# A change to a kernel

A Trainium2 kernel in raw Bass. Each change is traced through the code before it is run; then its result is given, and at the end why.

## The inputs

The reference program's inputs, by name, type and shape:

~~~text
L0_attn_x: float32 [4, 1024, 256]
L0_attn_wq: float32 [256, 256]
L0_attn_wk: float32 [256, 256]
L0_attn_wv: float32 [256, 256]
L0_attn_wo: float32 [256, 256]
L0_ffn_router_w: float32 [256, 8]
L0_ffn_router_b: float32 [8]
L0_ffn_w1: float32 [8, 256, 1024]
L0_ffn_b1: float32 [8, 1024]
L0_ffn_w2: float32 [8, 1024, 256]
L0_ffn_b2: float32 [8, 256]
L0_c: float32 [4, 256]
L0_wmod: float32 [256, 1536]
~~~

## The kernel

This version passes the check below. Parts that the changes do not touch are left out, as marked.

~~~python
from contextlib import ExitStack
import concourse.bass as bass
from concourse import mybir
ALU = mybir.AluOpType
ACT = mybir.ActivationFunctionType
AX = mybir.AxisListType
F32 = mybir.dt.float32
BF16 = mybir.dt.bfloat16
I32 = mybir.dt.int32
U32 = mybir.dt.uint32
P = 128
B, T, D = 4, 1024, 256
N = B * T
NT = T // P
NTALL = N // P
KD = D // P
NH, HD = 16, 16
HG = 4
NG = NH // HG
TOPK = 64
E, DFF, CAP = 8, 1024, 512
# ... lines 22 to 27 left out
def build_kernel(nc, x, wq, wk, wv, wo, router_w, router_b, w1, b1, w2, b2, c, wmod, out):
    with ExitStack() as ctx:
        def sb(name, shape, dt=F32):
            return ctx.enter_context(nc.sbuf_tensor(name, shape, dt))
        def sem(name):
            return ctx.enter_context(nc.semaphore(name))
# ... lines 34 to 36 left out
        ps = ctx.enter_context(nc.psum_tensor("ps", [P, 8, 512], F32))
# ... lines 38 to 49 left out
        bit_u = sb("bit_u", [P, 15, 3], U32)
        bit_f = sb("bit_f", [P, 15])
# ... lines 52 to 70 left out
        s_const, s_cload, s_mload, s_wload = sem("s_const"), sem("s_cload"), sem("s_mload"), [sem(f"s_wload{i}") for i in range(3)]
        s_ld, s_tab, s_mload2 = sem("s_ld"), sem("s_tab"), sem("s_mload2")
# ... lines 73 to 76 left out
        def sf(name, shape, dt=F32):
            return fst.enter_context(nc.sbuf_tensor(name, shape, dt))
# ... lines 79 to 87 left out
        y_mx = sf("y_mx", [P, 2, NT, 3 * NH])
        y_cnt = sf("y_cnt", [P, NT])
        y_ext = sf("y_ext", [P, 3])
# ... lines 91 to 99 stand in the diff
        qk = sf("qk", [P, NT, 2 * NH, HD])
        vv = sf("vv", [P, 2, NT, NH, HD + 1])
        k_st = sf("k_st", [P, 2, NT, HG, 2, HD])
        q_st = sf("q_st", [P, 2, NT, HG, 2, HD])
        o_tok = sf("o_tok", [P, NT, NH, HD])
        RUN = 256
        mx = sf("mx", [P, RUN])
        qm = sf("qm", [P, 2, RUN], BF16)
        k_far = sf("k_far", [P, T], BF16)
        k_max = sf("k_max", [P, 1])
        k_max1 = sf("k_max1", [P, 1])
        over = sf("over", [P, P], BF16)
        k_not = sf("k_not", [P, T], BF16)
        minus1 = sf("minus1", [P, 1], BF16)
        left = sf("left", [P, T], BF16)
        kd = sf("kd", [P, 2, T])
        ks = sf("ks", [P, 2, P])
        qx = sf("qx", [P, 2, T])
        uq = sf("uq", [P, T], BF16)
        q_has = sf("q_has", [P, P], BF16)
        z_rank = sf("z_rank", [P, P])
        wk_r = sf("wk_r", [P, P], BF16)
# ... lines 122 to 157 left out
        FAR = 2.0 ** 60
        f_const, f_ones, f_tri = sem("f_const"), sem("f_ones"), sem("f_tri")
        f_x, f_xr, f_xfree = (sem(n) for n in ("f_x", "f_xr", "f_xfree"))
        f_var, f_rstd, f_xhat, f_hT, f_yev, f_one, f_keep = (sem(n) for n in (
            "f_var", "f_rstd", "f_xhat", "f_hT", "f_yev", "f_one", "f_keep"))
        f_full = [sem(f"f_full{i}") for i in range(3)]
        f_free = [sem(f"f_free{i}") for i in range(3)]
        f_mfull, f_mfree, f_stage = sem("f_mfull"), sem("f_mfree"), sem("f_stage")
        f_kp, f_cnr, f_uq, f_wk, f_pv, f_O, f_osb = (sem(n) for n in (
# ... lines 167 to 172 stand in the diff
        f_x0 = [sem("f_x0_0"), sem("f_x0_1")]
        f_cexp, f_wt, f_n0 = sem("f_cexp"), sem("f_wt"), sem("f_n0")
        f_pr, f_out, f_var2, f_rstd2 = (sem(n) for n in ("f_pr", "f_out", "f_var2", "f_rstd2"))
# ... lines 176 to 182 left out
        ring_at, m_at, pv_at = {}, {}, {}
# ... lines 184 to 191 left out
        def free_of(u):
            return f_free[ring_at[u] % 3], ring_at[u] // 3 + 1
        def heads(g):
            return slice(HG * g, HG * g + HG)
# ... lines 196 to 199 left out
        LAST = B - 1
# ... lines 201 to 210 left out
        with nc.Block() as blk:
            @blk.tensor
            def _(pe):
# ... lines 214 to 217 left out
                def m_begin(k):
                    i = m_at[k] = len(m_at)
                    if i:
                        pe.wait_ge(f_mfree, i)
                def m_drained(k):
                    pe.wait_ge(f_mfree, m_at[k] + 1)
# ... lines 224 to 241 left out
                def other_mod():
                    u = ("MT",)
                    begin(u)
                    pe.wait_ge(s_mload2, 16)
                    mod_cols(buf(u)[:, 0, :], 2, 6).then_inc(full_of(u)[0], 1)
                def mod_as_rows():
                    u = ("MR",)
                    begin(u)
                    for bank, lo, n in ((0, 3 * D, 2 * D), (1, 5 * D, D)):
                        for k in range(KD):
                            m = pe.matmul(buf(u)[0:B, bank, 0:n], c_t[:, k, :], wmod_sb[:, k, lo:lo + n],
                                          start=k == 0, stop=k == KD - 1)
                    m.then_inc(full_of(u)[0], 1)
# ... lines 255 to 284 left out
                def rows(kind, n):
                    k = (kind, n)
                    m_begin(k)
                    half = int(kind[1])
                    pe.wait_ge(f_stage, staged(kind, n))
                    src = k_st if kind[0] == "K" else q_st
                    for q in range(4):
                        m = pe.transpose(ps[:, 7, q * P:(q + 1) * P], src[:, n % 2, 4 * half + q].rearrange("p h s d -> p (h s d)"),
                                         ident[:, :])
                    m.then_inc(f_mfull, 1)
                def zero_rank(n):
                    m_begin(("G", n))
                    pe.wait_ge(f_cnr, n + 1)
                    o = ps[:, 7, 0:P]
                    pe.matmul(o, partner[:, :], left[:, 0:P], start=True, stop=False)
                    pe.matmul(o, kinds[:, :], k_not[:, 0:P], start=False, stop=False)
                    pe.matmul(o, identb[:, :], back[:, :], start=False, stop=True).then_inc(f_mfull, 1)
                def own_key(n):
                    m_begin(("D", n))
                    pe.wait_ge(f_kp, n + 1 if n == 0 else n + 2)
# ... lines 305 to 307 left out
                def lost(n):
                    m_begin(("W", n))
                    pe.wait_ge(f_uq, n + 1 if n == 0 else n + 2)
# ... lines 311 to 313 left out
                        m = pe.matmul(o, k_opp[:, h, :], q_has[:, :], start=False, stop=True)
                    m.then_inc(f_mfull, 1)
                def scores(gi, u):
# ... lines 317 to 325 stand in the diff
                    for i, t0, w in UNITS[u]:
                        run = max(min(RUN - t0, w), 0)
                        last = (i, t0, w) == UNITS[u][-1]
                        for h in range(HG):
                            r = slice(32 * h, 32 * h + 32)
                            o = buf(("S", gi, u, h // 2))[:, h % 2, lo:lo + w]
                            key = ks[r, par, :] if i == 0 else kd[r, par, P * i:P * i + P]
                            m = pe.matmul(o, key, qx[r, par, t0:t0 + w], start=True, stop=not run)
                            if h % 2 and last and not run:
                                m.then_inc(full_of(("S", gi, u, h // 2))[0], 1)
                        for h in range(HG * (run > 0)):
                            r = slice(32 * h, 32 * h + 32)
                            o = buf(("S", gi, u, h // 2))[:, h % 2, lo:lo + run]
                            m = pe.matmul(o, over[r, :], qm[r, par, t0:t0 + run], start=False, stop=True)
                            if h % 2 and last:
                                m.then_inc(full_of(("S", gi, u, h // 2))[0], 1)
                        lo += w
                def chosen(gi, c, a):
                    u = ("Z", gi, c, a)
# ... lines 345 to 350 stand in the diff
                        m = pe.matmul(buf(u)[:, h % 2, :], wk_r[r, :], uq[r, 512 * c:512 * c + 512], start=True, stop=c == 1)
                    if c == 0:
                        for h in (2 * a, 2 * a + 1):
                            m = pe.matmul(buf(u)[:, h % 2, 0:P], take[:, :], neg_in[:, h, :], start=False, stop=True)
                    m.then_inc(full_of(u)[0], 1)
                def values(gi, u, i, c, lo, t0, w, first=False):
                    o = t0 - 512 * c
                    for h in range(HG):
                        m = pe.matmul(ps[32 * h:32 * h + HD + 1, 6, o:o + w], vv[:, (gi // NG) % 2, i, HG * (gi % NG) + h, :],
                                      p_of(gi, u)[:, h, lo:lo + w], start=first, stop=False, skip_group_check=True)
                    return m
                def pv(gi, u):
# ... lines 363 to 365 left out
                    else:
                        for a in range(2):
                            pe.wait_ge(*free_of(("Z", gi, c, a) if u in FIRST else ("S", gi, u, a)))
                    if gi == 0 and u == 0:
                        pe.wait_ge(f_n0, 1)
# ... lines 371 to 420 left out
                def project_o(b, half):
                    u = ("P", b, half)
                    begin(u)
                    pe.wait_ge(*free_of(("OT", b, half)))
# ... lines 425 to 438 left out
                def logits(b, hs):
                    m_begin(("L", b, hs))
                    for half in hs:
                        pe.wait_ge(*free_of(("HT", b, half)))
                    w, lo = P * len(hs), 512 * hs[0]
                    for k in range(KD):
                        for j in range(4):
                            m = pe.matmul(ps[32 * j:32 * j + 32, 7, 0:w], rw_sb[:, k, :], o_t[:, k, lo + w * j:lo + w * j + w],
# ... lines 447 to 461 left out
                turn_w(0)
                turn_w(1)
                project(0, 0)
# ... lines 465 to 478 stand in the diff
                    more, pre, post = n < GA, b + 1 < B, b > 0
# ... lines 480 to 485 stand in the diff
                    if g == 0 and post:
# ... lines 487 to 493 stand in the diff
                    if tiles:
                        project(b + 1, t0)
                    if gi:
                        pv(gi - 1, 8)
                    scores(gi, 2)
                    chosen(gi, 0, 1)
                    if more:
                        rows("K1", n)
                    pv(gi, 0)
                    scores(gi, 3)
# ... lines 504 to 508 left out
                    scores(gi, 4)
# ... lines 510 to 578 left out
            def _(sp):
# ... lines 580 to 622 left out
                for half in range(2):
                    ts = slice(4 * half, 4 * half + 4)
                    sp.wait_ge(f_x2, LAST + half + 1)
                    sp.dma_start(out_v[LAST][:, ts], xr[:, ts, 0:D]).then_inc(f_outl[half], 16)
                for half in range(2):
                    ts = slice(4 * half, 4 * half + 4)
                    sp.wait_ge(f_pr, LAST + half + 1)
                    sp.dma_start(h_v[LAST][:, ts], xr[:, ts, :]).then_inc(f_hout, 16)
# ... lines 631 to 635 left out
            def _(pool):
                def first_rstd(b, half):
                    ts = slice(4 * half, 4 * half + 4)
# ... lines 639 to 641 left out
                def second_rstd(b, hs):
                    ts = slice(4 * hs[0], 4 * hs[-1] + 4)
# ... lines 644 to 646 left out
                def stage(n):
                    b, g = divmod(n, NG)
                    if n >= 2:
                        pool.wait_ge(f_mfull, m_at["Q1", n - 2] + 1)
                    else:
                        pool.wait_ge(f_stage, 4)
                    for dst, lo in ((k_st, NH), (q_st, 0)):
                        for s in range(2):
                            m = pool.tensor_copy(dst[:, n % 2, :, :, s, :], qk[:, :, lo + HG * g:lo + HG * g + HG, :])
                        m.then_inc(f_stage, 1)
                def tri(gi, u):
                    for a in range(2):
                        pool.wait_ge(*free_of(("Z", gi, 0, a) if u == 1 else ("S", gi, u, a)))
                    lo = 0
                    for i, t0, w in UNITS[u]:
                        if t0 == P * i:
                            p = p_of(gi, u)[:, :, lo:lo + P]
                            m = pool.affine_select(p, p, [[0, HG], [1, P]], ALU.is_ge, 0.0, base=0, channel_multiplier=-1)
                        lo += w
                    m.then_inc(f_tri, 1)
                def keep(b, t):
                    pool.wait_ge(f_one, NT * b + t + 1)
# ... lines 669 to 675 stand in the diff
                pool.memset(ident[:, :], 0.0)
                pool.memset(half_neg[:, :], -0.5)
                pool.memset(rw_sb[:, :, :], 0.0)
# ... lines 679 to 683 left out
                pool.iota(first_of[:, :], [[-1, HD]], base=HD, channel_multiplier=0,
# ... lines 685 to 702 left out
                pool.memset(vv[:, :, :, :, HD:HD + 1], 1.0)
# ... lines 704 to 712 left out
                for h in range(HG):
                    lo = 32 * h
                    pool.affine_select(part_r[:, lo + HD:lo + 32], part_r[:, lo + HD:lo + 32], [[-1, HD]],
                                       ALU.not_equal, 1.0, base=-lo, channel_multiplier=1)
                    pool.affine_select(part_r[:, lo:lo + HD], part_r[:, lo:lo + HD], [[-1, HD]],
                                       ALU.not_equal, 1.0, base=-lo - HD, channel_multiplier=1)
                pool.drain().then_inc(f_const, 1)
# ... lines 720 to 729 stand in the diff
                    tiles = pre and g in (1, 2)
                    t0 = 4 * (g - 1)
                    if gi == 0:
# ... lines 733 to 751 left out
                        keep(b + 1, t0 + 3)
                    if g == 2 and pre:
                        stage(gi + 2)
# ... lines 755 to 760 stand in the diff
                for hs in halves(LAST):
                    second_rstd(LAST, hs)
                pool.wait_ge(f_flag, 1)
                general["POOL"] = pool.value_load(bad_f[0:1, 0:1])
            @blk.scalar
            def _(act):
                def take_w(i):
                    act.wait_ge(*full_of(("WT", i)))
                    for w in ((0, 1), (2,))[i]:
                        act.activation(w_t[:, :, w * D:(w + 1) * D],
                                       buf(("WT", i))[:, w % 2, :].rearrange("p (k d) -> p k d", k=KD), ACT.Copy).then_inc(f_wt, 1)
                    act.drain().then_inc(free_of(("WT", i))[0], 1)
                def take_mod_cols():
                    act.wait_ge(*full_of(("MT",)))
                    act.activation(mod_t[:, 2:6, :, :], buf(("MT",))[:, 0, 0:4 * KD * B].rearrange(
                        "p (j k b) -> p j k b", j=4, k=KD), ACT.Copy).then_inc(free_of(("MT",))[0], 1)
                def take_mod_rows():
                    act.wait_ge(*full_of(("MR",)))
# ... lines 779 to 800 stand in the diff
                    if kind == "K0":
                        act.activation(ks[:, n % 2, :], ps[:, 7, 0:P], ACT.Identity, scale=sgn[:, :])
                    out_r = kd[:, n % 2, lo:lo + 512] if kind[0] == "K" else qx[:, n % 2, lo:lo + 512]
                    act.activation(out_r, ps[:, 7, :], ACT.Relu, scale=sgn[:, :]).then_inc(f_mfree, 1)
                def exps(gi, u):
# ... lines 806 to 808 left out
                    for a in range(2):
                        w = ("S", gi, u, a)
                        act.wait_ge(*full_of(w))
                        act.activation(p_of(gi, u)[:, 2 * a:2 * a + 2, :], buf(w), ACT.Exp, scale=0.25).then_inc(free_of(w)[0], 1)
                def out_bank(gi, c):
                    i = 2 * gi + c
                    act.wait_ge(f_O, i + 1)
                    if i:
                        act.wait_ge(f_mfull, m_at["O", (i - 1) // 2, (i - 1) % 2] + 1)
                    act.activation(o_sb[:, :], ps[:, 6, :], ACT.Copy).then_inc(f_osb, 1)
                def evict_t(kind, b, half):
                    u = (kind, b, half)
                    act.wait_ge(*full_of(u))
                    act.activation(o_t[:, :, 512 * half:512 * half + 512], buf(u), ACT.Copy).then_inc(free_of(u)[0], 1)
                def take_logits(b, hs):
                    act.wait_ge(f_mfull, m_at["L", b, hs] + 1)
                    w = P * len(hs)
                    act.activation(lt[:, 0:w], ps[:, 7, 0:w], ACT.Copy).then_inc(f_mfree, 1)
                    act.drain().then_inc(f_lt, 1)
                def router_exp(b, hs):
                    ts = slice(4 * hs[0], 4 * hs[-1] + 4)
                    act.wait_ge(f_lm, b + 1 + (b == LAST) * hs[-1])
                    act.activation(logit[:, ts, :], logit[:, ts, :], ACT.Exp).then_inc(f_lexp, 1)
                act.wait_ge(s_cload, 16)
                act.activation(c_sig, c_sb, ACT.Exp, scale=-1.0)
                act.drain().then_inc(f_cexp, 1)
                take_w(0)
                take_w(1)
# ... lines 837 to 851 stand in the diff
                    more, pre, post = n < GA, b + 1 < B, b > 0
# ... lines 853 to 861 stand in the diff
                        evict_y(b + 1, t0)
                    if gi:
                        out_bank(gi - 1, 1)
                    exps(gi, 2)
                    if more:
                        rows("K1", n)
# ... lines 868 to 872 left out
                    if more:
                        rows("Q0", n)
# ... lines 875 to 906 left out
                general["ACT"] = act.value_load(bad_f[0:1, 0:1])
                router_exp(LAST, (1,))
            @blk.vector
# ... lines 910 to 927 stand in the diff
                    dve.drain().then_inc(f_ones, 1)
                def router_constants():
                    dve.tensor_reduce(e_of_q[:, :], ident[:, :].rearrange("p (a e) -> p e a", e=E), AX.X, ALU.add)
# ... lines 931 to 934 left out
                def silu():
# ... lines 936 to 938 left out
                    dve.reciprocal(c_sig, c_sig)
                    dve.drain()
                    dve.tensor_tensor(c_sig, c_sig, c_sb, ALU.mult).then_inc(f_csig, 1)
                def take_c():
                    m_full(("C",))
                    dve.tensor_copy(c_t[:, :, :], ps[:, 7, 0:KD * B].rearrange("p (k b) -> p k b", k=KD)).then_inc(f_mfree, 1)
                    dve.drain().then_inc(f_ct, 1)
                def take_first_mod():
                    m_full(("M01",))
                    n = KD * B
                    dve.tensor_copy(mod_t[:, 0, :, :].rearrange("p k b -> p (k b)"), ps[:, 7, 0:n])
                    dve.tensor_scalar(mod_t[:, 1, :, :].rearrange("p k b -> p (k b)"), ps[:, 7, n:2 * n], 1.0, None,
                                      ALU.add).then_inc(f_mfree, 1)
# ... lines 952 to 965 left out
                    dve.tensor_scalar(mod_rows[:, D:2 * D], mod_rows[:, D:2 * D], 1.0, None, ALU.add)
                    dve.drain().then_inc(f_mod, 1)
                def first_half_keys():
# ... lines 969 to 1013 stand in the diff
                    if b:
                        dve.wait_ge(f_x, 16 * (2 * (b - 1) + half + 1))
                    else:
                        dve.wait_ge(f_x0[half], 16)
                    ts = slice(4 * half, 4 * half + 4)
# ... lines 1019 to 1024 left out
                    dve.tensor_scalar(var_e[:, ts], mv[:, ts, 1], EPS, None, ALU.add).then_inc(f_var, 1)
                def normalize(b, half):
                    dve.wait_ge(f_rstd, 2 * b + half + 1)
                    for t in range(4 * half, 4 * half + 4):
                        dve.tensor_scalar(x_in[:, t % 4, :], x_in[:, t % 4, :] if b else xr[:, t, 0:D], mv[:, t, 0:1], rstd[:, t:t + 1],
                                          ALU.subtract, ALU.mult).then_inc(f_xhat, 1)
                def modulate(b, half):
                    u = ("T", b, half)
# ... lines 1033 to 1039 left out
                    dve.drain().then_inc(free_of(u)[0], 1)
                    dve.nop().then_inc(f_hT, 1)
                    dve.nop().then_inc(f_xfree, 1)
# ... lines 1043 to 1053 stand in the diff
                    dve.drain()
                    dve.tensor_reduce(y_ext[:, 0:1], y_mx[:, b % 2, :, 0:2 * NH], AX.XY, ALU.max)
                    dve.tensor_reduce(y_ext[:, 1:2], y_mx[:, b % 2, :, 0:2 * NH], AX.XY, ALU.min)
                    dve.tensor_reduce(y_ext[:, 2:3], y_cnt[:, :], AX.X, ALU.max)
# ... lines 1058 to 1062 left out
                def key_counts(n):
                    kx = kd[:, n % 2, :]
                    dve.wait_ge(f_mfree, m_at["K1", n] + 1)
                    dve.tensor_scalar(k_not[:, :], kx, 0.0, None, ALU.is_le)
                    dve.drain()
                    dve.tensor_tensor_scan(left[:, :], k_not[:, :], minus1[:, :].to_broadcast([P, T]), TOPK + 0.5,
                                           ALU.add, ALU.add)
                    dve.drain().then_inc(f_cnr, 1)
                def keys(n):
                    par = n % 2
                    kx = kd[:, par, :]
                    dve.tensor_tensor_scan(mx[:, :], kx[:, 0:RUN], kx[:, 0:RUN], 0.0, ALU.max, ALU.max)
                    dve.tensor_reduce(k_max1[:, :], kx[:, RUN:T], AX.X, ALU.max)
# ... lines 1076 to 1086 left out
                    dve.scalar_tensor_tensor(kx, kx, k_max[:, :], k_far[:, :], ALU.subtract, ALU.add).then_inc(f_kp, 1)
                def queries(n):
                    par = n % 2
                    dve.wait_ge(f_mfree, m_at["Q1", n] + 1)
# ... lines 1091 to 1093 left out
                    dve.drain().then_inc(f_uq, 1)
                def zero_rank(n):
                    m_full(("G", n))
                    dve.tensor_scalar(z_rank[:, :], ps[:, 7, 0:P], 15872.0, 2.0 ** -6, ALU.add, ALU.max).then_inc(f_mfree, 1)
                    dve.drain()
                    with nc.allow_low_precision("compared with half-integers of seven bits"):
                        dve.reciprocal(wk_r[:, :], z_rank[:, :]).then_inc(f_wk, 1)
                def losers(n):
                    b, g = divmod(n, NG)
                    m_full(("D", n))
                    for h in range(HG):
                        j = NH + HG * g + h
                        m = dve.scalar_tensor_tensor(lw[:, h, :], ps[:, 7, h * P:(h + 1) * P], y_mx[:, b % 2, 0, j:j + 1],
                                                     tie[:, :], ALU.subtract, ALU.is_lt)
                    m.then_inc(f_mfree, 1)
                def negatives(n):
                    m_full(("W", n))
                    dve.tensor_tensor(neg_in[:, :, :], ps[:, 7, :].rearrange("p (h t) -> p h t", h=HG),
                                      thr_w[:, :].unsqueeze(1).to_broadcast([P, HG, P]), ALU.is_ge).then_inc(f_mfree, 1)
                def mask(gi, c, a):
                    u = ("Z", gi, c, a)
                    dve.wait_ge(*free_of(("S", gi, FIRST[c], a)))
                    dve.wait_ge(*full_of(u))
                    pb = p_of(gi, FIRST[c])[:, 2 * a:2 * a + 2, :]
                    dve.scalar_tensor_tensor(pb, buf(u), 1.0, pb, ALU.is_gt, ALU.mult).then_inc(free_of(u)[0], 1)
                def out_rows_of(gi, c):
# ... lines 1120 to 1124 left out
                    dve.tensor_tensor(o_tok[:, 4 * c:4 * c + 4, heads(gi % NG), :], o4[:, :, :, 0:HD],
                                      o_inv[:, :, :].unsqueeze(3).to_broadcast([P, 4, HG, HD]), ALU.mult).then_inc(f_mfree, 1)
# ... lines 1127 to 1135 left out
                def take_weights(b):
                    m_full(("WO", b))
                    dve.tensor_copy(wo_t[:, :, :], ps[:, 7, :].rearrange("p (k d) -> p k d", k=KD)).then_inc(f_mfree, 1)
                def take_mod(b):
                    m_full(("BC", b))
                    dve.tensor_copy(bc[:, :], ps[:, 7, :]).then_inc(f_mfree, 1)
                def residual(b, half):
# ... lines 1143 to 1147 left out
                    dve.tensor_tensor(x4, buf(u).rearrange("p a (t d) -> p (a t) d", d=D), x4, ALU.add).then_inc(free_of(u)[0], 1)
# ... lines 1149 to 1156 left out
                    if half or b == LAST:
                        ts = slice(4 * half * (b == LAST), 4 * half + 4)
                        dve.drain()
                        dve.tensor_scalar(var_e2[:, ts], mv2[:, ts, 1], EPS, None, ALU.add).then_inc(f_var2, 1)
# ... lines 1161 to 1172 left out
                def second_norm(b, half):
# ... lines 1174 to 1176 left out
                    ts = range(4 * half, 4 * half + 4)
# ... lines 1178 to 1184 left out
                def router_max(b, hs):
                    m_full(("LT", b, hs))
                    ts = slice(4 * hs[0], 4 * hs[-1] + 4)
                    n = len(tiles_of(hs))
                    for a in range(len(hs)):
                        lg = ps[:, 7, a * P:(a + 1) * P].rearrange("p (j e) -> p j e", j=4)[:, :, 0:E]
                        dst = logit[:, ts, :].rearrange("p (j a) e -> p a j e", a=len(hs))[:, a]
                        m = dve.tensor_tensor(dst, lg, rb_sb[:, :].unsqueeze(1).to_broadcast([P, 4, E]), ALU.add)
                    m.then_inc(f_mfree, 1)
# ... lines 1194 to 1199 left out
                def router_share(b, hs):
                    ts = slice(4 * hs[0], 4 * hs[-1] + 4)
# ... lines 1202 to 1205 left out
                    dve.reciprocal(l_max[:, ts], l_max[:, ts])
                    dve.drain()
                    dve.tensor_tensor(xr[:, ts, D:ROW], logit[:, ts, :], l_max[:, ts].unsqueeze(2).to_broadcast([P, n, E]),
                                      ALU.mult)
                    dve.tensor_tensor(probs[:, b * NT + ts.start:b * NT + ts.stop, :], logit[:, ts, :],
                                      l_max[:, ts].unsqueeze(2).to_broadcast([P, n, E]), ALU.mult)
                    dve.drain().then_inc(f_pr, 1)
                def good_rows():
                    dve.tensor_reduce(y_ext[:, 0:1], z_lo[:, :, :], AX.XY, ALU.min)
# ... lines 1215 to 1219 left out
                    dve.tensor_scalar(good[:, 4:5], y_most[:, :], 3.0 * NH, None, ALU.is_le)
                    dve.drain().then_inc(f_good, 1)
                def flag():
                    m_full(("F",))
                    dve.tensor_reduce(good[0:1, 0:1], ps[0:1, 7, 0:5], AX.X, ALU.add).then_inc(f_mfree, 1)
                    dve.drain()
                    dve.tensor_scalar(bad_f[:, :], good[0:1, 0:1], 5.0 * P, None, ALU.is_lt).then_inc(f_flag, 1)
# ... lines 1227 to 1249 stand in the diff
                    more, pre, post = n < GA, b + 1 < B, b > 0
                    tiles = pre and g in (1, 2)
                    t0 = 4 * (g - 1)
# ... lines 1253 to 1256 left out
                    if gi == GA - 1:
                        gate_weights(b)
                        take_weights(b)
# ... lines 1260 to 1265 stand in the diff
                    if tiles:
                        one_feature(b + 1, t0)
                    if g == 0 and pre:
# ... lines 1269 to 1281 left out
                    if tiles:
                        one_feature(b + 1, t0 + 1)
# ... lines 1284 to 1345 left out
        y_abs = sg("y_abs", [P, 2, 3 * NH, HD])
        y_val = sg("y_val", [P, 2, 3 * NH, HD])
# ... lines 1348 to 1351 left out
        y_one = sg("y_one", [P, 2, 3 * NH, HD], BF16)
        qkv = sg("qkv", [P, NT, 3, NH, HD])
        q_st = sg("q_st", [P, NT, HG, 2, HD])
        k_st = sg("k_st", [P, NT, HG, 2, HD])
# ... lines 1356 to 1375 left out
        s_causal = sem("s_causal")
        s_x, s_xr = sem("s_x"), sem("s_xr")
        s_x_free, s_xr_free = sem("s_x_free"), sem("s_xr_free")
        s_var, s_rstd = sem("s_var"), sem("s_rstd")
        s_xhat, s_xT, s_hT, s_qkv = sem("s_xhat"), sem("s_xT"), sem("s_hT"), sem("s_qkv")
        s_yev, s_one, s_keep = sem("s_yev"), sem("s_one"), sem("s_keep")
        s_stage, s_rT, s_rows, s_qt = sem("s_stage"), sem("s_rT"), sem("s_rows"), sem("s_qt")
        s_S, s_m, s_p, s_pk, s_pT, s_pts, s_O = (sem(n) for n in
                                                ("s_S", "s_m", "s_p", "s_pk", "s_pT", "s_pts", "s_O"))
        s_otok, s_oT, s_oev, s_Y, s_x2 = (sem(n) for n in ("s_otok", "s_oT", "s_oev", "s_Y", "s_x2"))
        s_woga, s_woT, s_bc = (sem(n) for n in ("s_woga", "s_woT", "s_bc"))
        s_h2, s_h2T, s_h2ev, s_log, s_lm, s_lexp = (sem(n) for n in
                                                    ("s_h2", "s_h2T", "s_h2ev", "s_log", "s_lm", "s_lexp"))
        s_pr, s_out, s_var2, s_rstd2 = (sem(n) for n in ("s_pr", "s_out", "s_var2", "s_rstd2"))
        with nc.Block() as blk:
# ... lines 1391 to 1409 left out
            def _(pool):
                with pool.If(general["POOL"] == 1):
# ... lines 1412 to 1417 left out
                    with pool.Fori(0, B) as b:
# ... lines 1419 to 1421 left out
                        for t in range(NT):
# ... lines 1423 to 1425 left out
                            pool.tensor_tensor(qkv[:, t].rearrange("p j h d -> p (j h) d"), y_val[:, t % 2],
                                               y_one[:, t % 2], ALU.mult).then_inc(s_keep, 1)
# ... lines 1428 to 1432 left out
            def _(act):
                with act.If(general["ACT"] == 1):
                    with act.Fori(0, B) as b:
                        for t in range(NT):
# ... lines 1437 to 1441 left out
                            act.activation(y_val[:, t % 2].rearrange("p h d -> p (h d)"), y, ACT.Copy).then_inc(s_yev, 1)
                        with act.Fori(0, NG) as g:
# ... lines 1444 to 1446 left out
                            act.activation(k_rows[:, :], ps[:, 2:4, :].rearrange("p a b -> p (a b)"),
                                           ACT.Copy).then_inc(s_rows, 1)
                            with act.Fori(0, NT) as i:
                                for j in range(HG):
# ... lines 1451 to 1455 left out
                                    act.activation(prob_t[:, :, :].rearrange("p a b -> p (a b)"),
                                                   ps[:, 6:8, :].rearrange("p a b -> p (a b)"), ACT.Copy).then_inc(s_pts, 1)
                        for t in range(NT):
                            act.wait_ge(s_oT, NT * b + t + 1)
                            act.activation(o_t[:, t % 2].rearrange("p k t -> p (k t)"), ps[:, t % 2, 0:KD * P],
                                           ACT.Copy).then_inc(s_oev, 1)
                        for t in range(NT):
                            act.wait_ge(s_h2T, NT * b + t + 1)
                            act.activation(h_t[:, t % 2].rearrange("p k t -> p (k t)"), ps[:, 4 + t % 2, 0:KD * P],
                                           ACT.Copy).then_inc(s_h2ev, 1)
# ... lines 1466 to 1469 left out
            def _(pe):
                pe.br_ne(general["PE"], 1, on_true="pe_done", on_false="pe_general").branch_hint(ahead["PE"])
                with nc.body("pe_general", valid_engines=[pe.engine]):
                    with pe.Fori(0, B) as b:
# ... lines 1474 to 1552 left out
                        for t in range(NT):
# ... lines 1554 to 1556 left out
                            lo = ps[:, 6, t * E:(t + 1) * E]
# ... lines 1558 to 1565 left out
            def _(dve):
                dve.br_ne(general["DVE"], 1, on_true="dve_done", on_false="dve_general").branch_hint(ahead["DVE"])
                with nc.body("dve_general", valid_engines=[dve.engine]):
# ... lines 1569 to 1572 left out
                    with dve.Fori(0, B) as b:
# ... lines 1574 to 1593 left out
                        for t in range(NT):
                            dve.tensor_scalar(x_in[:, t, :], x_in[:, t, :], mv[:, t, 0:1], rstd[:, t:t + 1],
                                              ALU.subtract, ALU.mult).then_inc(s_xhat, 1)
# ... lines 1597 to 1744 left out
        s_gT, s_gq, s_cnt, s_tot = sem("s_gT"), sem("s_gq"), sem("s_cnt"), sem("s_tot")
        s_held, s_off, s_sel, s_slT, s_oh, s_ids, s_idx = (sem(n) for n in (
            "s_held", "s_off", "s_sel", "s_slT", "s_oh", "s_ids", "s_idx"))
        s_b1in, s_b, s_b1T, s_b1 = sem("s_b1in"), sem("s_b"), sem("s_b1T"), sem("s_b1")
        s_w12 = [sem(f"s_w12_{i}") for i in range(WB)]
        s_g = [sem(f"s_g{e}") for e in range(E)]
        s_g0 = [sem(f"s_g0_{q}") for q in range(CC)]
        s_tT0 = sem("s_tT0")
        s_sc = sem("s_sc")
        s_tT, s_tt, s_L1, s_h1, s_L2, s_L2free, s_ctr = (sem(n) for n in (
            "s_tT", "s_tt", "s_L1", "s_h1", "s_L2", "s_L2free", "s_ctr"))
        L1_BANKS = (2, 3, 6)
        with nc.Block() as blk:
# ... lines 1758 to 1881 left out
            def _(act):
                act.wait_ge(s_gT, 1)
                act.activation(gate_q[:, :, :], ps[:, 0, 0:2 * P].rearrange("p (a b) -> p a b", a=2),
                               ACT.Copy).then_inc(s_gq, 1)
# ... lines 1886 to 2054 left out
~~~

## The check

Each version is built for the chip and then run in the instruction-level simulator with its race detector on. The run must end, and the outputs must be finite and agree with the reference within bounds. A version can fail by a data race, a semaphore race, a deadlock, NaN or inf, wrong values, a read of memory that it has not written, or a refusal by the build. The simulator fills memory that was never written with NaN and refuses most reads of bytes that still belong to an earlier tile. The race detector takes semaphore waits and drains, with what follows from them, as order. Queue order serves between TensorE's matmuls and transposes, except in the row-tile case below; on another engine it does not order a compute instruction's write after an earlier compute instruction's read, whatever the distance. It also counts as data races, when nothing orders them, two engines on one PSUM bank and 32-partition quadrant, reads included; two matmuls from different row tiles of one tiling mode into one bank and quadrant; and two Pool instructions in which different Q7 cores both read or both write the same 16 partitions, the cores being counted from each operand's start partition. A wait on an engine's compute instruction covers its earlier compute instructions. Most reads of SBUF or PSUM bytes last written under another tensor's name are refused, padding included.

## Change 1, to the kernel above

~~~diff
--- before.py
+++ after.py
@@ -91,9 +91,9 @@
         y_hi = sf("y_hi", [P, 1])
         y_lo = sf("y_lo", [P, 1])
         y_most = sf("y_most", [P, 1])
-        y_abs = sf("y_abs", [P, 2, 3 * NH, HD])
-        y_val = sf("y_val", [P, 2, 3 * NH, HD])
-        y_one = sf("y_one", [P, 2, 3 * NH, HD], BF16)
+        y_abs = sf("y_abs", [P, 3, 3 * NH, HD])
+        y_val = sf("y_val", [P, 3, 3 * NH, HD])
+        y_one = sf("y_one", [P, 3, 3 * NH, HD], BF16)
         x_in = sf("x_in", [P, 4, D])
         h_t = sf("h_t", [P, KD, 512])
         o_t = sf("o_t", [P, KD, T])
@@ -167,6 +167,7 @@
             "f_kp", "f_cnr", "f_uq", "f_wk", "f_pv", "f_O", "f_osb"))
         f_otok, f_x2, f_woga, f_h2, f_hev, f_lm, f_lexp, f_lt = (sem(n) for n in (
             "f_otok", "f_x2", "f_woga", "f_h2", "f_hev", "f_lm", "f_lexp", "f_lt"))
+        f_late = sem("f_late")
         f_good, f_goods, f_flag, f_hout = (sem(n) for n in ("f_good", "f_goods", "f_flag", "f_hout"))
         f_outl = [sem("f_outl0"), sem("f_outl1")]
         f_csig, f_ct, f_mod01, f_mraw, f_mod = (sem(n) for n in ("f_csig", "f_ct", "f_mod01", "f_mraw", "f_mod"))
@@ -317,9 +318,10 @@
                     par = gi % 2
                     if u == 0:
                         pe.wait_ge(f_kp, gi + 2)
-                        pe.wait_ge(f_uq, gi + 2)
+                        if gi:
+                            pe.wait_ge(f_uq, gi + 2)
                     if gi == 0 and u == 2:
-                        mod_as_rows()
+                        pe.wait_ge(f_late, 1)
                     for a in range(2):
                         begin(("S", gi, u, a))
                     lo = 0
@@ -345,6 +347,8 @@
                     if a == 0 and c == 0:
                         pe.wait_ge(f_wk, gi + 1)
                         m_drained(("W", gi))
+                    if gi == 0 and c == 1 and a == 0:
+                        pe.wait_ge(f_uq, 2)
                     begin(u)
                     for h in (2 * a, 2 * a + 1):
                         r = slice(32 * h, 32 * h + 32)
@@ -465,14 +469,14 @@
                 turn_x(0, 1)
                 for t in range(1, NT):
                     project(0, t)
+                other_mod()
                 rows("K0", 0)
+                mod_as_rows()
                 rows("Q0", 0)
-                other_mod()
                 pe.wait_ge(f_ones, 1)
                 zero_rank(0)
+                rows("K1", 0)
                 own_key(0)
-                rows("K1", 0)
-                rows("Q1", 0)
                 for gi in range(GA):
                     b, g = divmod(gi, NG)
                     n = gi + 1
@@ -480,6 +484,9 @@
                     tiles = pre and g in (1, 2)
                     t0 = 4 * (g - 1)
                     scores(gi, 0)
+                    if gi == 0:
+                        rows("Q1", 0)
+                        scores(gi, 1)
                     lost(gi)
                     if gi:
                         pv(gi - 1, 7)
@@ -487,7 +494,8 @@
                         weights_o(b - 1)
                     if gi == GA - 1:
                         weights_o(b)
-                    scores(gi, 1)
+                    if gi:
+                        scores(gi, 1)
                     chosen(gi, 0, 0)
                     if more:
                         rows("K0", n)
@@ -669,7 +677,7 @@
                     pool.wait_ge(*free_of(("Y", b, t)))
                     if b and t == 0:
                         pool.drain()
-                    val, one = y_val[:, t % 2], y_one[:, t % 2]
+                    val, one = y_val[:, (NT * b + t) % 3], y_one[:, (NT * b + t) % 3]
                     pool.tensor_tensor(qk[:, t], val[:, 0:2 * NH], one[:, 0:2 * NH], ALU.mult)
                     pool.tensor_tensor(vv[:, b % 2, t, :, 0:HD], val[:, 2 * NH:3 * NH], one[:, 2 * NH:3 * NH], ALU.mult)
                     pool.drain().then_inc(f_keep, 1)
@@ -720,10 +728,6 @@
                 first_rstd(0, 1)
                 for t in range(NT):
                     keep(0, t)
-                for k in range(15):
-                    for m in range(3):
-                        pool.memset(bit_u[:, k, m:m + 1], (m + 1) << (28 - 2 * k))
-                    pool.memset(bit_f[:, k:k + 1], float(1 << (28 - 2 * k)))
                 for gi in range(GA):
                     b, g = divmod(gi, NG)
                     pre, post = b + 1 < B, b > 0
@@ -755,6 +759,10 @@
                     tri(gi, 8)
                     if g == 0:
                         stage(gi + 3)
+                for k in range(15):
+                    for m in range(3):
+                        pool.memset(bit_u[:, k, m:m + 1], (m + 1) << (28 - 2 * k))
+                    pool.memset(bit_f[:, k:k + 1], float(1 << (28 - 2 * k)))
                 pool.wait_ge(s_const, 2)
                 pool.affine_select(before_e[:, :], same_e[:, :], [[1, P]], ALU.is_gt, 0.0, base=0,
                                    channel_multiplier=-1)
@@ -779,22 +787,21 @@
                     act.activation(mod_rows[:, 0:2 * D], buf(("MR",))[0:B, 0, :], ACT.Copy)
                     act.activation(g_row, buf(("MR",))[0:B, 1, 0:D], ACT.Copy).then_inc(free_of(("MR",))[0], 1)
                     act.drain().then_inc(f_mraw, 1)
-                def stage_half(half):
+                def stage_half(kind, half):
                     act.wait_ge(f_keep, 4 * half + 4)
                     ts = slice(4 * half, 4 * half + 4)
-                    for dst, lo in ((k_st, NH), (q_st, 0)):
-                        for s in range(2):
-                            m = act.activation(dst[:, 0, ts, :, s, :], qk[:, ts, lo:lo + HG, :], ACT.Copy)
-                        m.then_inc(f_stage, 1)
+                    dst, lo = (k_st, NH) if kind == "K" else (q_st, 0)
+                    act.activation(dst[:, 0, ts, :, 0, :], qk[:, ts, lo:lo + HG, :], ACT.Copy)
+                    act.activation(dst[:, 0, ts, :, 1, :], qk[:, ts, lo:lo + HG, :], ACT.Copy).then_inc(f_stage, 1)
                 def evict_y(b, t):
                     u = ("Y", b, t)
                     i = NT * b + t
                     act.wait_ge(*full_of(u))
                     y = buf(u).rearrange("p a b -> p (a b)")[:, 0:3 * D]
-                    if i >= 2:
-                        act.wait_ge(f_keep, i - 1)
-                    act.activation(y_abs[:, t % 2].rearrange("p h d -> p (h d)"), y, ACT.Abs).then_inc(f_yev, 1)
-                    act.activation(y_val[:, t % 2].rearrange("p h d -> p (h d)"), y, ACT.Copy).then_inc(free_of(u)[0], 1)
+                    if i >= 3:
+                        act.wait_ge(f_keep, i - 2)
+                    act.activation(y_abs[:, i % 3].rearrange("p h d -> p (h d)"), y, ACT.Abs).then_inc(f_yev, 1)
+                    act.activation(y_val[:, i % 3].rearrange("p h d -> p (h d)"), y, ACT.Copy).then_inc(free_of(u)[0], 1)
                 def rows(kind, n):
                     act.wait_ge(f_mfull, m_at[kind, n] + 1)
                     lo = 512 * int(kind[1])
@@ -837,15 +844,17 @@
                 evict_y(0, 0)
                 for t in range(1, 7):
                     evict_y(0, t)
-                stage_half(0)
+                stage_half("K", 0)
                 evict_y(0, 7)
                 act.wait_ge(f_ones, 1)
+                take_mod_cols()
                 rows("K0", 0)
+                stage_half("Q", 0)
                 rows("Q0", 0)
-                take_mod_cols()
-                stage_half(1)
+                take_mod_rows()
+                stage_half("K", 1)
+                stage_half("Q", 1)
                 rows("K1", 0)
-                rows("Q1", 0)
                 for gi in range(GA):
                     b, g = divmod(gi, NG)
                     n = gi + 1
@@ -853,9 +862,9 @@
                     tiles = pre and g in (1, 2)
                     t0 = 4 * (g - 1)
                     exps(gi, 0)
+                    if gi == 0:
+                        rows("Q1", 0)
                     exps(gi, 1)
-                    if gi == 0:
-                        take_mod_rows()
                     if more:
                         rows("K0", n)
                     if tiles:
@@ -910,18 +919,21 @@
             def _(dve):
                 def m_full(k):
                     dve.wait_ge(f_mfull, m_at[k] + 1)
-                def constants():
-                    dve.memset(ps[:, 6, :], 0.0).then_inc(f_n0, 1)
+                def one_per_head():
                     dve.memset(onesz[:, :, :], 0.0)
                     dve.memset(minus1[:, :], -1.0)
                     dve.drain()
                     for h in range(HG):
                         dve.memset(onesz[32 * h:32 * h + 32, h, :], 1.0)
+                def clear_out_bank():
+                    dve.memset(ps[:, 6, :], 0.0).then_inc(f_n0, 1)
+                def pair_constants():
                     dve.wait_ge(f_const, 1)
                     dve.tensor_reduce(sgn[:, :], ident[:, :].rearrange("p (h s d) -> p s h d", s=2, d=HD)[:, 0], AX.XY, ALU.add)
                     dve.tensor_tensor(partner[:, :], part_r[:, :], ident[:, :], ALU.add)
                     dve.tensor_scalar(kinds[:, :], part_r[:, :], -16384.0, None, ALU.mult)
                     dve.tensor_scalar(take[:, :], ident[:, :], 8192.0, None, ALU.mult)
+                def sign_constants():
                     dve.drain()
                     dve.scalar_tensor_tensor(kinds[:, :], ident[:, :], 512.0, kinds[:, :], ALU.mult, ALU.add)
                     dve.tensor_scalar(sgn[:, :], sgn[:, :], 2.0, -1.0, ALU.mult, ALU.add)
@@ -969,45 +981,60 @@
                     dve.wait_ge(f_mfree, m_at["K0", 0] + 1)
                     h = slice(0, 512)
                     dve.tensor_scalar(k_not[:, h], kd[:, 0, h], 0.0, None, ALU.is_le)
+                    dve.tensor_tensor_scan(mx[:, :], kd[:, 0, 0:RUN], kd[:, 0, 0:RUN], 0.0, ALU.max, ALU.max)
                     dve.drain()
                     dve.tensor_tensor_scan(left[:, h], k_not[:, h], minus1[:, :].to_broadcast([P, 512]), TOPK + 0.5,
                                            ALU.add, ALU.add)
                     dve.drain().then_inc(f_cnr, 1)
-                    dve.tensor_tensor_scan(mx[:, :], kd[:, 0, 0:RUN], kd[:, 0, 0:RUN], 0.0, ALU.max, ALU.max)
-                    dve.tensor_scalar(k_far[:, h], k_not[:, h], -FAR, None, ALU.mult)
+                    dve.tensor_reduce(k_max1[:, :], kd[:, 0, RUN:512], AX.X, ALU.max)
                     dve.scalar_tensor_tensor(kb[:, :], k_not[:, 0:P], FAR, kd[:, 0, 0:P], ALU.mult, ALU.add)
                     dve.scalar_tensor_tensor(k_one[:, :, :], kd[:, 0, 0:P].unsqueeze(1).to_broadcast([P, HG, P]), 0.0,
                                              onesz[:, :, :], ALU.is_gt, ALU.mult)
+                    dve.tensor_tensor(k_max1[:, :], k_max1[:, :], mx[:, RUN - 1:RUN], ALU.max)
+                    dve.drain().then_inc(f_kp, 1)
+                def first_rank():
+                    m_full(("G", 0))
+                    dve.tensor_scalar(z_rank[:, :], ps[:, 7, 0:P], 15872.0, 2.0 ** -6, ALU.add, ALU.max).then_inc(f_mfree, 1)
+                    dve.tensor_scalar(k_far[:, 0:512], k_not[:, 0:512], -FAR, None, ALU.mult)
                     dve.scalar_tensor_tensor(k_opp[:, :, :], ks[:, 0, :].unsqueeze(1).to_broadcast([P, HG, P]), 0.0,
                                              onesz[:, :, :], ALU.is_lt, ALU.mult)
+                def first_keys_ready():
+                    dve.wait_ge(f_mfree, m_at["K1", 0] + 1)
+                    h = slice(0, 512)
+                    dve.tensor_reduce(k_max[:, :], kd[:, 0, 512:T], AX.X, ALU.max)
+                    dve.drain()
+                    dve.tensor_tensor(k_max[:, :], k_max[:, :], k_max1[:, :], ALU.max)
+                    dve.drain()
+                    dve.tensor_scalar(ks[:, 0, :], ks[:, 0, :], k_max[:, :], None, ALU.subtract)
+                    dve.wait_ge(f_mfree, m_at["Q0", 0] + 1)
+                    dve.scalar_tensor_tensor(qm[:, 0, :], mx[:, :], k_max[:, :], qx[:, 0, 0:RUN], ALU.subtract, ALU.mult)
+                    dve.scalar_tensor_tensor(kd[:, 0, h], kd[:, 0, h], k_max[:, :], k_far[:, h], ALU.subtract, ALU.add)
                     dve.drain().then_inc(f_kp, 1)
                 def first_half_queries():
-                    dve.wait_ge(f_mfree, m_at["Q0", 0] + 1)
                     h = slice(0, 512)
                     dve.scalar_tensor_tensor(uq[:, h], qx[:, 0, h], 0.0, left[:, h], ALU.is_gt, ALU.mult)
                     dve.tensor_scalar(q_has[:, :], qx[:, 0, 0:P], 0.0, 1024.0, ALU.is_gt, ALU.mult)
                     dve.drain().then_inc(f_uq, 1)
+                def first_weights():
+                    with nc.allow_low_precision("compared with half-integers of seven bits"):
+                        dve.reciprocal(wk_r[:, :], z_rank[:, :]).then_inc(f_wk, 1)
                 def second_half_keys():
-                    dve.wait_ge(f_mfree, m_at["K1", 0] + 1)
                     h = slice(512, T)
                     dve.tensor_scalar(k_not[:, h], kd[:, 0, h], 0.0, None, ALU.is_le)
+                    dve.drain()
+                    dve.tensor_scalar(k_far[:, h], k_not[:, h], -FAR, None, ALU.mult)
+                    dve.drain()
+                    dve.scalar_tensor_tensor(kd[:, 0, h], kd[:, 0, h], k_max[:, :], k_far[:, h], ALU.subtract,
+                                             ALU.add).then_inc(f_late, 1)
+                def second_half_queries():
+                    h = slice(512, T)
                     dve.tensor_copy(carry[:, :], left[:, 511:512])
                     dve.drain()
                     dve.tensor_tensor_scan(left[:, h], k_not[:, h], minus1[:, :].to_broadcast([P, 512]), carry[:, :],
                                            ALU.add, ALU.add)
                     dve.drain()
-                    dve.tensor_reduce(k_max1[:, :], kd[:, 0, RUN:T], AX.X, ALU.max)
-                    dve.tensor_scalar(k_far[:, h], k_not[:, h], -FAR, None, ALU.mult)
                     dve.tensor_tensor(n_lo[:, :], n_lo[:, :], left[:, T - 1:T], ALU.min)
-                    dve.drain()
-                    dve.tensor_tensor(k_max[:, :], mx[:, RUN - 1:RUN], k_max1[:, :], ALU.max)
-                    dve.drain()
-                    dve.tensor_scalar(ks[:, 0, :], ks[:, 0, :], k_max[:, :], None, ALU.subtract)
-                    dve.scalar_tensor_tensor(kd[:, 0, :], kd[:, 0, :], k_max[:, :], k_far[:, :], ALU.subtract, ALU.add).then_inc(f_kp, 1)
-                    dve.scalar_tensor_tensor(qm[:, 0, :], mx[:, :], k_max[:, :], qx[:, 0, 0:RUN], ALU.subtract, ALU.mult)
-                def second_half_queries():
                     dve.wait_ge(f_mfree, m_at["Q1", 0] + 1)
-                    h = slice(512, T)
                     dve.scalar_tensor_tensor(uq[:, h], qx[:, 0, h], 0.0, left[:, h], ALU.is_gt, ALU.mult)
                     dve.drain().then_inc(f_uq, 1)
                 def norm_stats(b, half):
@@ -1043,11 +1070,11 @@
                 def one_feature(b, t):
                     i = NT * b + t
                     dve.wait_ge(f_yev, i + 1)
-                    val, one, mx_t = y_abs[:, t % 2], y_one[:, t % 2], y_mx[:, b % 2, t, :]
+                    val, one, mx_t = y_abs[:, i % 3], y_one[:, i % 3], y_mx[:, b % 2, t, :]
                     dve.tensor_reduce(mx_t, val, AX.X, ALU.max)
                     dve.drain()
-                    if i >= 2:
-                        dve.wait_ge(f_keep, i - 1)
+                    if i >= 3:
+                        dve.wait_ge(f_keep, i - 2)
                     dve.scalar_tensor_tensor(one, val, 1.0, mx_t.unsqueeze(2).to_broadcast([P, 3 * NH, HD]),
                                              ALU.mult, ALU.is_equal, accum_out=y_cnt[:, t:t + 1]).then_inc(f_one, 1)
                 def feature_limits(b):
@@ -1227,23 +1254,26 @@
                 silu()
                 norm_stats(0, 0)
                 take_c()
+                one_per_head()
                 normalize(0, 0)
+                clear_out_bank()
                 take_first_mod()
+                pair_constants()
                 modulate(0, 0)
                 norm_stats(0, 1)
+                sign_constants()
                 normalize(0, 1)
                 one_feature(0, 0)
                 modulate(0, 1)
-                one_feature(0, 1)
-                constants()
-                for t in range(2, NT):
+                for t in range(1, NT):
                     one_feature(0, t)
                 first_half_keys()
+                first_rank()
+                first_keys_ready()
+                losers(0)
                 first_half_queries()
-                zero_rank(0)
-                losers(0)
+                first_weights()
                 second_half_keys()
-                second_half_queries()
                 for gi in range(GA):
                     b, g = divmod(gi, NG)
                     n = gi + 1
@@ -1260,6 +1290,7 @@
                     mask(gi, 0, 0)
                     mask(gi, 0, 1)
                     if gi == 0:
+                        second_half_queries()
                         router_constants()
                         feature_limits(0)
                         finish_mod()
~~~

### Trace

**1. Hunks.**
- `y_abs`, `y_val`, `y_one` grow from 2 to 3 slots.
- New semaphore `f_late`.
- `scores`: `f_uq` is waited on only for gi>0. At gi=0, u=2 the wait is on `f_late`, and `mod_as_rows` leaves.
- `chosen(0,1,0)` waits `f_uq`>=2.
- PE prelude: MT, K0, MR, Q0, G, K1, D. Q1 moves after `scores(0,0)`, followed by `scores(0,1)`.
- Pool: `keep` indexes modulo 3, and the `bit_u`/`bit_f` memsets move to the end.
- ACT: `stage_half(kind, half)`, `evict_y` modulo 3, evictions reordered.
- DVE: constants split in three or more parts. First-half and second-half work for `k_far`, `k_opp`, `k_max`, `k_max1`, `kd`, `left`, `uq` is reordered. `one_feature` indexes modulo 3.

**2. Three-slot ring.** Does `evict_y` i=3 overwrite slot 0 too early? It waits `f_keep`>=1, which is keep(0). That keep followed `f_one`>=1, hence the read of `y_abs[:,0]`. i=2 has no wait and a fresh slot. i=8 (b=1,t=0) uses slot 2 and waits for 6, keep(5), and 5%3=2. i=31 uses slot 1 and waits for 29, keep(28), and 28%3=1. `keep` uses `(NT*b+t)%3`, the same index. Consistent. Growth is 3072+3072+1536 = 7680 bytes per partition; the total cannot be formed from the printed lines.

**3. Ring of banks 0-5.** The order is Y5, Y6, Y7, MT, MR, S(0,0,0), S(0,0,1), S(0,1,0). MT needs Y5's slot and MR needs Y6's, both evicted by ACT before `take_mod_cols`. S(0,0,0) needs Y7, S(0,0,1) needs MT, S(0,1,0) needs MR. ACT frees MT and MR before `rows("K1",0)`. No cycle.

**4. Bank 7 chain.** The order is K0, Q0, G, K1, D, Q1, W, and `m_begin` waits for every earlier drain.
- G is freed by DVE `first_rank`, after `first_half_keys`, which needs K0 only.
- K1 is freed by ACT after `stage_half("Q",1)`.
- D is freed by `losers(0)`, after `first_keys_ready`, which needs K1 and Q0.
- Q1: ACT runs it after `exps(0,0)`, which needs `scores(0,0)`, which needs `f_kp`>=2 from `first_keys_ready`.
- W begins after Q1 is freed and needs `f_uq`>=1, given by `first_half_queries`.

Each increment of `f_mfree` follows the one before through the next user's wait, so the mixed ACT/DVE increments stay ordered.

**5. `f_stage`.** The order remains K0, Q0, K1, Q1, values 1 to 4. `staged` is left out, but the sequence matches the old one. Each increment sits on the second activation, and its wait covers the first.

**6. Score operands.** Do units 0 and 1 read second halves? `UNITS` is left out. `tri` ties Z(gi,0,·) to unit 1, which makes unit 1 the key-tile-0 unit for the first query half. The printed lines contradict nothing there. For u>=2, `kd[:,0,512:T]` is covered by `f_late` and `qx[512:]` by W's `m_begin`, which waits for Q1's drain.

**7. `k_opp` and `q_has`.** `lost(0)` waits `f_uq`>=1. `first_rank` writes `k_opp` before several drains, and `q_has` lies just before the drain that increments. The in-place subtraction on `ks` follows the `k_opp` read with two drains between. Closed.

**8. `uq` second half.** DVE runs `second_half_queries` after mask(0,0,1). The PE has issued chosen(0,0,·) for that without needing `f_uq`=2; chosen(0,1,0) waits for 2. No cycle seen, and the values stay gi+2 for later groups.

**9. `first_half_keys`, instruction by instruction.** After `drain().then_inc(f_cnr, 1)` come:
- `tensor_reduce(k_max1, kd[RUN:512])`, which writes `k_max1`.
- `scalar_tensor_tensor(kb, ...)`.
- `scalar_tensor_tensor(k_one, ...)`.
- `tensor_tensor(k_max1, k_max1, mx[:, RUN-1:RUN], max)`, which reads and writes `k_max1`.

`mx` was written before two drains, so that operand is ordered. Is `k_max1` ordered? No drain and no wait stands between the reduce and the last instruction; the next drain, `f_kp`, comes after. The Trainium skill, in its VectorE page, says the pipeline flush between DVE instructions does not make a same-engine read-after-write safe. It also measures one intervening instruction as removing the stale read. Two intervene here, so silicon would probably give the right value. The stated detector, however, takes only waits and drains as order, and neither covers this pair. The two accesses are a write, then a read plus a write, of the same four bytes per partition.

**10. Other same-engine pairs on DVE.** `first_keys_ready`: `k_max` reduce, drain, max with `k_max1`, drain, uses. `second_half_keys`: `k_not`, drain, `k_far`, drain, `kd`. `second_half_queries`: `carry`, drain, scan, drain, `n_lo` and `uq`. `first_weights` reads `z_rank` several drains after its write. `sign_constants` opens with a drain before it rereads `sgn` and `kinds`. Each dependence has a drain; only `k_max1` in step 9 has none.

**11. Remaining moves.** The bank 6 memset runs earlier; the ring holds banks 0-5 and the small products bank 7, so nothing printed uses bank 6 then. `take_mod_rows` writes `g_row` earlier; its storage is left out. Readers of `bit_u` are not printed in this block.

**12. Weighing.** The slot arithmetic, the bank 7 chain and `f_late` hold. The unordered pair on `k_max1` occurs on every schedule, early, before the first scores. If the detector accepted queue distance for a read after a write, the version would likely pass; its stated rule does not. A reported data race in `first_half_keys` is the expected first failure.

Verdict before the run: it fails with a data race (chance of passing: 38 in 100).

### Result

The version failed with a data race.

~~~text
RaceCondition: Single-core race (core 0)
READ(k_max1) without proper synchronization with prior op WRITE(k_max1) which is DVE instruction #69, but this READ is only synchronized with DVE instructions through #68.
Prior Instruction I-6345 : DVE TensorReduce out=[dt.float32@k_max1_set:[[1, 128], [1, 1]]] in=[dt.float32@kd_set+256:[[2048, 128], [1, 256]]] op=AluOpType.max axis=AxisListType.X 
Current Instruction I-6348 : DVE TensorTensor out=[dt.float32@k_max1_set:[[1, 128], [1, 1]]] in=[dt.float32@k_max1_set:[[1, 128], [1, 1]], dt.float32@mx_set+255:[[256, 128], [1, 1]]] op=AluOpType.max 
~~~

## Trying a fix

Step 9 found it: I-6345, DVE instruction #69, is the `tensor_reduce` writing `k_max1`, and I-6348 is the `tensor_tensor` reading it, synchronized only through #68. The repair can drain DVE between them; directly before the reader keeps the change's order. Other printed DVE pairs have drains.

~~~diff
--- before.py
+++ after.py
@@ -991,4 +991,5 @@
                     dve.scalar_tensor_tensor(k_one[:, :, :], kd[:, 0, 0:P].unsqueeze(1).to_broadcast([P, HG, P]), 0.0,
                                              onesz[:, :, :], ALU.is_gt, ALU.mult)
+                    dve.drain()
                     dve.tensor_tensor(k_max1[:, :], k_max1[:, :], mx[:, RUN - 1:RUN], ALU.max)
                     dve.drain().then_inc(f_kp, 1)
~~~

The added drain orders the write and the later read and write of `k_max1`; the drain that raises `f_kp` still covers the result. No semaphore count or byte total changes. The risk is a second fault that the early stop hid: the left-out `UNITS` may need `f_late` sooner, the left-out storage of `g_row` may still be in use, or a left-out reader may need `bit_u` earlier. The printed chains otherwise hold, so passing is more likely than not. Chance of passing: 77 in 100.

The patched version passed the check.

The run confirms that the added drain closes the reported pair and that the check finds no second fault; the patched version was not run on a chip. The patch cures the fault and keeps the whole change. It also adds order that the pair does not need: the combine into `k_max1` now waits for the `kb` and `k_one` instructions too. A drain directly behind the reduce would order the pair too. No hunk was tested alone.

## Why change 1 failed

The deciding rule is the check's: between DVE instructions only waits and drains, with what follows from them, order a read after a write.

The kernel before the change reduced `k_max1` in `second_half_keys`, and a `dve.drain()` preceded the reader.

On a chip, harm is unlikely: the VectorE page of the Trainium skill reports that one intervening DVE instruction removed the stale read in the cases it measured, and here two intervene. This pair was not run there, and the page gives no guarantee.

The trace in hindsight. The verdict before the run was right. Step 9 decided it, and step 10 rightly found a drain for each of the other DVE dependences it listed. Step 6 rested on the left-out `UNITS`, step 5 on the left-out `staged`, step 3 on the left-out `buf`, and step 11 left the storage of `g_row` open. The patched version keeps the three-slot ring, the bank 7 order, `f_late` and the moved constants, so those doubts are settled for the simulator, the unformed space total of step 2 included.

To carry over. When DVE work is regrouped and a reduction is split into a partial result and a later combine, check that a drain or wait stands between the write of the partial and its read. Unrelated instructions in between do not count for this checker, even where the measured chip cases were cured by one.
